# A change to a kernel

A Trainium2 kernel in raw Bass. Each change is traced through the code before it is run; then its result is given, and at the end why.

## The inputs

From the reference program:

~~~python
kernel_name = 'mk_lm_tower_d1_tok_ids768_r4_78cf5c'
~~~

The reference program's inputs, by name, type and shape:

~~~text
x: int32 [8, 512]
L0_tok_quantum_params: float32 [8000, 3, 6, 2]
L0_tok_post_w: float32 [192, 6]
L0_tok_post_b: float32 [192]
L0_attn_W_qkv: float32 [192, 576]
L0_attn_b_qkv: float32 [576]
L0_ffn_Wg: float32 [192, 8]
L0_ffn_W1: float32 [8, 192, 384]
L0_ffn_b1: float32 [8, 384]
L0_ffn_W2: float32 [8, 384, 192]
L0_ffn_b2: float32 [8, 192]
~~~

## The kernel

This version passes the check below. Parts that the changes do not touch are left out, as marked.

~~~python
import itertools
import math
from contextlib import ExitStack
import numpy as np
import concourse.bass as bass
from concourse import mybir
ALU = mybir.AluOpType
ACT = mybir.ActivationFunctionType
AX = mybir.AxisListType
F32 = mybir.dt.float32
I32 = mybir.dt.int32
U32 = mybir.dt.uint32
BF16 = mybir.dt.bfloat16
QUBITS = 6
# ... lines 15 to 21 left out
CHUNK_BATCHES = (4, 4)
def build(nc, token_ids, angles, emb_two, emb_raw, qkv_w, gate_w, up_w, down_w, out):
    P = 128
    TOKENS = token_ids.shape[0] * token_ids.shape[1]
    BATCHES, SEQ = token_ids.shape
    D = qkv_w.shape[1] // 3
    D1 = D - P
    K1 = D1 + 1
    TILES = SEQ // P
    T = TOKENS // P
    E = gate_w.shape[1]
    HID = up_w.shape[1] // E
    HC = HID // P
    SCALE = 1.0 / math.sqrt(D)
    REGION = TOKENS + P
    STEP = 4
    BLOCKS = -(-(2 * TOKENS // P + E - 1) // STEP) * STEP
    STEPS = BLOCKS // STEP
    ROWS = E * REGION + 2 * STEP * P
    RING = 4
    CHUNKS = len(CHUNK_BATCHES)
    LAST = [sum(CHUNK_BATCHES[:c + 1]) for c in range(CHUNKS)]
    TILE0 = [(LAST[c] - CHUNK_BATCHES[c]) * TILES for c in range(CHUNKS)]
    COUNT = [n * TILES for n in CHUNK_BATCHES]
    CT = max(COUNT)
    LATE = [LAST[c] - 2 for c in range(CHUNKS - 1)]
    USED = ANGLES - QUBITS
    F = P // TILES
    PU = QUBITS + 1
    UNIT = 2 * QUBITS + 3
    GATE = UNIT + 1
    SHARE, DEST = UNIT + 1, UNIT + 2
    SHIFT = QUBITS + 2
    routed = nc.dram_tensor("routed", (ROWS, F), F32, kind="Internal").ap()
    ids_view = token_ids.rearrange("b (p j) -> p b j", j=TILES)
    out_rows = out.rearrange("b s d -> (b s) d")
    out_view = out.rearrange("b (p j) d -> b p (j d)", j=TILES)
    ctx = ExitStack()
    with ctx:
        def sb(name, shape, dt=F32):
            return ctx.enter_context(nc.sbuf_tensor(name, shape, dt))
        def sem(name):
            return ctx.enter_context(nc.semaphore(name))
# ... lines 65 to 97 left out
        ev = sb("ev", [P, T, F])
        u = sb("u", [P, T, F])
        ident = sb("ident", [P, P])
        ones = sb("ones", [P, P])
        before_f = sb("before_f", [P, P])
        before = sb("before", [P, P], BF16)
# ... lines 104 to 125 left out
        m2 = sb("m2", [P, D])
# ... lines 127 to 133 left out
        var2_w = sb("var2_w", [P, TILES, GATE + E])
        form_d = sb("form_d", [F, 2, E, E])
# ... lines 136 to 142 stand in the diff
        angle_room = [angle_stages[:, :, :, :].rearrange("p a t f -> p (a t f)"), 0]
        def behind(room, pattern, **sizes):
# ... lines 145 to 148 left out
        u_rep = sb("u_rep", [P, 2, TILES, TILES, F])
        w_rep = sb("w_rep", [P, 2, TILES, TILES, F])
# ... lines 151 to 161 left out
        prob = sb("prob", [P, TILES, SEQ])
        context_t = sb("context_t", [P, P])
        rinv = sb("rinv", [P, TILES])
        at = sb("at", [P, P])
# ... lines 166 to 180 left out
        slot_e = sb("slot_e", [P, 2, TILES, E])
        slot_r = sb("slot_r", [P, 2, TILES])
        slot = sb("slot", [P, BATCHES, 2, TILES], I32)
        rows = sb("rows", [P, BATCHES, 2, TILES, F])
        a2t = sb("a2t", [P, P])
        hres = sb("hres", [P, BATCHES, TILES * D])
        count_i = sb("count_i", [P, E], I32)
        nblk_i = sb("nblk_i", [P, E], I32)
        nblk = sb("nblk", [P, E])
        cum = sb("cum", [P, 2, E])
        skip = sb("skip", [P, E])
# ... lines 192 to 194 left out
        t_i = sb("t_i", [P, 3, BLOCKS], I32)
        xb = behind(up_room_1, "p (r n f) -> p r n f", r=RING, n=STEP, f=F)
# ... lines 197 to 201 left out
        bank_a = ctx.enter_context(nc.psum_tensor("bank_a", [P, TILES, 512], F32))
        bank_b = ctx.enter_context(nc.psum_tensor("bank_b", [P, 2, 512], F32))
        bank_c = ctx.enter_context(nc.psum_tensor("bank_c", [P, 512], F32))
        bank_d = ctx.enter_context(nc.psum_tensor("bank_d", [P, 512], F32))
        ids_in = sem("ids_in")
        angles_in = [sem(f"angles_in{c}") for c in range(CHUNKS)]
# ... lines 208 to 212 left out
        const_done = sem("const_done")
# ... lines 214 to 222 left out
        centered = sem("centered")
        lift_done = sem("lift_done")
# ... lines 225 to 230 stand in the diff
        weights_done = sem("weights_done")
        m2_centered = sem("m2_centered")
# ... lines 233 to 236 left out
        up_copied = sem("up_copied")
        ev_done = sem("ev_done")
# ... lines 239 to 245 stand in the diff
        wt_done = sem("wt_done")
        wt_copied = sem("wt_copied")
        s_done = sem("s_done")
        max_done = sem("max_done")
        w_rep_done = sem("w_rep_done")
        queries_done = sem("queries_done")
        queries_copied = sem("queries_copied")
# ... lines 253 to 255 left out
        context_copied = sem("context_copied")
        pv_done = sem("pv_done")
        pu_done = sem("pu_done")
        at_done = sem("at_done")
        at_copied = sem("at_copied")
        t2_done = sem("t2_done")
        t2_copied = sem("t2_copied")
# ... lines 263 to 269 left out
        gates_done = sem("gates_done")
        a2t_done = sem("a2t_done")
        a2t_copied = sem("a2t_copied")
        h2_done = sem("h2_done")
        h2_copied = sem("h2_copied")
        slot_done = sem("slot_done")
        scattered = sem("scattered")
        h2_out = sem("h2_out")
        count_done = sem("count_done")
        table_done = sem("table_done")
        block_in = [sem(f"block_in{r}") for r in range(RING)]
# ... lines 281 to 294 left out
        def _(sp):
            sp.dma_start(ids[:, :, :], ids_view).then_inc(ids_in, 16)
            sp.dma_start(lift[:, :, :], emb_two).then_inc(small_in, 16)
            sp.dma_start(wqkv0[:, :], qkv_w[0:P, :]).then_inc(small_in, 16)
            sp.dma_start(wqkv1[:, :], qkv_w[P:D + 1, :]).then_inc(small_in, 16)
            sp.dma_start(raw[:, :], emb_raw).then_inc(small_in, 16)
            sp.dma_start(wg0[:, :], gate_w[0:P, :]).then_inc(small_in, 16)
# ... lines 302 to 314 stand in the diff
                sp.dma_start(out_view[b], hres[:, b, :]).then_inc(h2_out, 16)
            def load_block(m):
                row = sp.value_load(t_i[0:1, 0, m:m + 1], min_val=0, max_val=ROWS - P)
                sp.dma_start(xb[:, m // STEP % RING, m % STEP, :], routed[bass.ds(row, P), :]
                             ).then_inc(block_in[m // STEP % RING], 16)
            sp.sem_inc(landed, 1)
# ... lines 321 to 327 stand in the diff
                if m + RING * STEP < BLOCKS:
                    load_block(m + RING * STEP)
            sp.wait_ge(h2_out, 16 * BATCHES)
        @block.gpsimd
        def _(pool):
            steps = [0]
            def step(instruction):
                steps[0] += 1
                instruction.then_inc(pool_step, 1)
            def join():
                pool.wait_ge(pool_step, steps[0])
# ... lines 339 to 342 left out
            def gather_angles(first, last):
                for t in range(first, last):
                    b, j = divmod(t, TILES)
                    c = [b < n for n in LAST].index(True)
                    pool.indirect_dma_start(out=theta_all[:, t, :], out_offset=None, in_=angles,
                                            in_offset=bass.IndirectOffsetOnAxis(ids[:, b, j:j + 1], 0)
# ... lines 349 to 351 left out
            gather_angles(0, T)
            def rstd1(c):
                pool.wait_ge(var1_done, c + 1)
                n = COUNT[c]
                pool.tensor_tensor(rs1[:, 0:n], ve1[:, 0:n], minus_half[:, 0:n], ALU.pow).then_inc(rs1_done, 1)
# ... lines 357 to 370 stand in the diff
                pool.wait_ge(ones_done, 1)
                step(pool.affine_select(out=before_f[:, :], in_=ones[:, :], compare_op=ALU.is_gt, fill=0.0, base=0,
                                        pattern=[[1, P]], channel_multiplier=-1))
                pool.wait_ge(rows_clear, 1)
                step(pool.memset(rows[:, :, :, :, UNIT:UNIT + 1], 1.0))
# ... lines 376 to 378 left out
                join()
                step(pool.tensor_copy(blk[:, :], blk_i[:, :]))
                step(pool.tensor_copy(exp_f[:, :], exp_i[:, :]))
                step(pool.tensor_copy(before[:, :], before_f[:, :]))
# ... lines 383 to 398 stand in the diff
                first_of_expert = pool.value_load(t_i[0:1, 1, m:m + 1], min_val=1, max_val=BLOCKS + 1)
# ... lines 400 to 402 left out
                pool.indirect_dma_start(
# ... lines 404 to 406 left out
                    oob_is_err=False, compute_op=ALU.add).then_inc(added[m % STEP], 16)
        @block.vector
        def _(dve):
            steps = [0]
            def step(instruction):
                steps[0] += 1
                instruction.then_inc(dve_step, 1)
            def join():
                dve.wait_ge(dve_step, steps[0])
            def quadrants(dst, src, width, done):
                for j in range(TILES):
                    r = slice(j * F, (j + 1) * F)
                    last = dve.tensor_copy(dst[r, j, :], src[r, 0:width])
                last.then_inc(done, 1)
            step(dve.memset(half_pi[:, :], math.pi / 2))
            dve.memset(ones[:, :], 1.0).then_inc(ones_done, 1)
            step(dve.memset(form_d[:, :, :, :], 0.0))
# ... lines 424 to 431 stand in the diff
            step(dve.memset(u[:, :, PU:SHIFT + 1], 1.0))
            dve.wait_ge(ident_done, 1)
            dve.wait_ge(small_in, 16 * 6)
            step(dve.tensor_reduce(lift_sum[:, :], lift[:, :, 0:D], AX.X, ALU.add))
            join()
# ... lines 437 to 450 left out
            def reduce_angles(c):
                n = COUNT[c]
                theta = theta_all[:, TILE0[c]:TILE0[c] + n, 0:USED]
                count, near, fold = [a[:, 0:n, 0:USED] for a in (turns, turned, folded)]
                dve.wait_ge(angles_in[c], 16 * n)
                cstep(dve.tensor_scalar(count, theta, 1 / (2 * math.pi), ROUNDER, ALU.mult, ALU.add))
                cjoin()
                cstep(dve.tensor_scalar(count, count, ROUNDER, None, ALU.subtract))
                cjoin()
                cstep(dve.scalar_tensor_tensor(theta, count, -TWO_PI_HIGH, theta, ALU.mult, ALU.add))
                cjoin()
                cstep(dve.scalar_tensor_tensor(theta, count, -TWO_PI_LOW, theta, ALU.mult, ALU.add))
                cjoin()
                dve.tensor_scalar(near, theta, PI_BELOW, -PI_BELOW, ALU.min, ALU.max).then_inc(reduced, 1)
                dve.wait_ge(reduced, c + 1)
                dve.scalar_tensor_tensor(fold, near, -1.0, near, ALU.mult, ALU.max).then_inc(folded_done, 1)
# ... lines 467 to 483 left out
            def rotations(c):
                n = COUNT[c]
                r, t = of(bloch, n), of(turn, n)
                both_rows = [P, QUBITS, 2, n]
                if c > 0 and n != COUNT[c - 1]:
                    set_constants(n)
                dve.wait_ge(trig_done, 2 * c + 2)
                s0, c0 = sin_of(c, 0, 0), cos_of(c, 0, 0)
                cstep(dve.tensor_copy(r[:, :, 1:8:6], c0.unsqueeze(2).to_broadcast(both_rows)))
                cstep(dve.tensor_tensor(r[:, :, 2:5:2], s0.unsqueeze(2).to_broadcast(both_rows),
                                        cos_of(c, 0, 1).unsqueeze(2).to_broadcast(both_rows), ALU.mult))
                cstep(dve.tensor_tensor(r[:, :, 3], s0, sin_of(c, 0, 1), ALU.mult))
                cstep(dve.scalar_tensor_tensor(r[:, :, 5], s0, -1.0, sin_of(c, 0, 1), ALU.mult, ALU.mult))
                cstep(dve.tensor_scalar(of(turn_s, n), sin_of(c, 1, 0), -1.0, None, ALU.mult))
                cstep(dve.tensor_tensor(t[:, :, 0], cos_of(c, 1, 1), cos_of(c, 1, 0), ALU.mult))
                cstep(dve.tensor_scalar(t[:, :, 1], sin_of(c, 1, 1), -1.0, None, ALU.mult))
                cstep(dve.tensor_tensor(t[:, :, 2], cos_of(c, 1, 1), sin_of(c, 1, 0), ALU.mult))
# ... lines 501 to 626 left out
            def sums(c):
# ... lines 628 to 654 left out
            def expectations(c):
# ... lines 656 to 674 left out
                dve.tensor_tensor(ev[:, TILE0[c]:TILE0[c] + n, 0:QUBITS].rearrange("p t q -> p q t"), z, x,
                                  ALU.subtract).then_inc(ev_done, 1)
            circuit_parts = (rotations, matrices, strings, pairs, sums, expectations)
            set_constants(COUNT[0])
            step(dve.memset(spread0[:, :, :], 0.0))
            step(dve.memset(spread1[:, :, :], 0.0))
            step(dve.memset(pad_rows[:, :, :], 0.0))
# ... lines 682 to 690 stand in the diff
            step(dve.tensor_tensor(m2[:, :], bank_a[:, 2, 0:D], raw[:, 0:D], ALU.add))
            delta = ident[0:E, 0:E].unsqueeze(1).to_broadcast([E, E, E])
            dve.tensor_tensor(form_d[0:E, 1, :, :], bank_a[0:E, 3, 0:E].unsqueeze(2).to_broadcast([E, E, E]), delta,
                              ALU.mult).then_inc(score_spread, 1)
            join()
            step(dve.tensor_reduce(m2_sum[:, :], m2[:, :], AX.X, ALU.add))
            join()
            step(dve.tensor_scalar(m2_mean[:, :], m2_sum[:, :], 1.0 / D, None, ALU.mult))
            join()
# ... lines 700 to 706 stand in the diff
            dve.wait_ge(m2t_done, 1)
            def diagonal(tensor, m):
                a = tensor[:, :, :]
                return bass.AP(a.tensor, a.offset, [[a.ap[0][0], m], [P + GATE, E], [1, GATE]])
            dve.tensor_copy(mt0[:, :], bank_c[:, 0:P])
            dve.tensor_copy(mt1[:, :], bank_c[0:K1, P:2 * P])
# ... lines 713 to 744 stand in the diff
                scale = rs1[:, 0:n].unsqueeze(2).to_broadcast([P, n, PU])
                dve.wait_ge(rs1_done, c + 1)
                dve.tensor_tensor(u[:, tiles, 0:PU], ev[:, tiles, 0:PU], scale, ALU.mult).then_inc(u_done, 1)
                step(dve.tensor_tensor(form_s[:, 0:n, 0], form_s[:, 0:n, 0],
                                       rs1[:, 0:n].unsqueeze(2).to_broadcast([P, n, E]), ALU.mult))
# ... lines 750 to 773 stand in the diff
                dve.wait_ge(pv_done, b + 1)
                pu = bank_c[:, 0:P].rearrange("p (j f) -> p j f", f=F)[:, :, 0:E]
                step(dve.reciprocal(rinv[:, :], pu[:, :, PU]))
                join()
                dve.tensor_tensor(ev[:, b * TILES:(b + 1) * TILES, PU:UNIT], pu,
                                  rinv[:, :].unsqueeze(2).to_broadcast([P, TILES, E]), ALU.mult).then_inc(pu_done, 1)
            def shares(b):
                dve.wait_ge(gap_exp, b + 1)
                step(dve.tensor_scalar(gap_1[:, :], gap_e[:, :], 1.0, None, ALU.add))
                join()
                step(dve.reciprocal(rows[:, b, 0, :, SHARE], gap_1[:, :]))
                join()
                step(dve.tensor_tensor(rows[:, b, 1, :, SHARE], rows[:, b, 0, :, SHARE], gap_e[:, :], ALU.mult))
                join()
                step(dve.tensor_tensor(shared[:, :, :, :], mask[:, b % 2],
                                       rows[:, b, :, :, SHARE:SHARE + 1].to_broadcast([P, 2, TILES, E]), ALU.mult))
                join()
                dve.tensor_tensor(ev[:, b * TILES:(b + 1) * TILES, GATE:GATE + E], shared[:, 0], shared[:, 1], ALU.add
                                  ).then_inc(gates_done, 1)
            def slots(b):
                dve.wait_ge(rank_done, b + 1)
                rank = bank_c[:, P:P + TILES * E].rearrange("p (j e) -> p j e", e=E)
                dve.tensor_tensor(slot_e[:, :, :, :], mask[:, b % 2],
                                  rank.unsqueeze(1).to_broadcast([P, 2, TILES, E]), ALU.mult).then_inc(rank_read, 1)
                dve.wait_ge(rank_read, b + 1)
                step(dve.tensor_reduce(slot_r[:, :, :], slot_e[:, :, :, :], AX.X, ALU.add))
                join()
                dve.scalar_tensor_tensor(slot[:, b], choice[:, b % 2], float(REGION), slot_r[:, :, :],
                                         ALU.mult, ALU.add).then_inc(slot_done, 1)
            def variance2(b):
                dve.wait_ge(t2_done, b + 1)
                dve.tensor_copy(t2[:, :, :], bank_c[:, 2 * P:2 * P + TILES * (GATE + E)].rearrange("p (j f) -> p j f", j=TILES)
                                ).then_inc(t2_copied, 1)
                dve.wait_ge(t2_copied, b + 1)
                step(dve.tensor_tensor(var2_p[:, :, :], t2[:, :, 0:GATE], ev[:, b * TILES:(b + 1) * TILES, 0:GATE],
                                       ALU.mult))
                join()
                step(dve.tensor_reduce(var2_s[:, :], var2_p[:, :, :], AX.X, ALU.add))
                join()
                dve.tensor_scalar(ve2[:, :], var2_s[:, :], 1.0 / D, EPS, ALU.mult, ALU.add).then_inc(var2_done, 1)
            def route(b):
# ... lines 815 to 832 left out
            def normed(b):
                dve.wait_ge(rs2_done, b + 1)
                dve.tensor_tensor(gap_2[:, :], gap[:, :], rs2[:, :], ALU.mult).then_inc(gap_done, 1)
                step(dve.tensor_tensor(
# ... lines 837 to 879 stand in the diff
            step(dve.tensor_scalar(nblk_i[:, :], count_i[:, :], 7, None, ALU.arith_shift_right))
            join()
# ... lines 882 to 908 left out
            dve.sem_inc(table_done, 1)
            def own_expert(s):
                dve.wait_ge(block_in[s % RING], 16 * STEP * (s // RING + 1))
# ... lines 912 to 916 left out
            def weighted(m):
# ... lines 918 to 920 left out
                dve.tensor_scalar(y[:, m % STEP, :], bank_b[:, m % 2, 0:D],
                                  xb[:, m // STEP % RING, m % STEP, SHARE:SHARE + 1], None, ALU.mult).then_inc(y_done, 1)
# ... lines 923 to 932 left out
        def _(act):
            def trig(c):
                n = COUNT[c]
                if c >= 2:
                    act.wait_ge(ev_done, c - 1)
# ... lines 938 to 943 left out
            def up_copy():
                act.wait_ge(up_done, 1)
                act.copy(up_all[:, :], bank_a[:, 0, 0:HID]).then_inc(up_copied, 1)
            def keys_copy(b):
                act.wait_ge(keys_done, b + 1)
                act.copy(keys_t[:, b % 3, :], bank_d[:, :]).then_inc(keys_copied, 1)
            def wt_copy(b):
                act.wait_ge(wt_done, b + 1)
                act.copy(wt[:, b % 2, :], bank_a[:, 3, 0:P]).then_inc(wt_copied, 1)
            def queries_copy(b):
                act.wait_ge(queries_done, b + 1)
# ... lines 955 to 961 stand in the diff
            def softmax(b, h):
                act.wait_ge(st_done, 2 * b + h + 1)
                if b > 0:
                    act.wait_ge(context_done, b)
# ... lines 966 to 975 stand in the diff
                    act.wait_ge(gates_done, b)
                act.activation(gap_e[:, :], gap_2[:, :], ACT.Exp).then_inc(gap_exp, 1)
# ... lines 978 to 1012 stand in the diff
                if m >= STEP:
                    act.wait_ge(y_mm, m - STEP + 1)
                act.activation(hid[:, n, :, :], bank_a[:, 0:HC, n * P:(n + 1) * P], ACT.Gelu).then_inc(gelu_done, 1)
            def xt_copy(s):
# ... lines 1017 to 1019 left out
                act.copy(xt[:, :, :].rearrange("p n t -> p (n t)"), bank_d[:, :]).then_inc(xt_copied, 1)
# ... lines 1021 to 1029 left out
        def _(pe):
            pe.wait_ge(ident_done, 1)
            pe.wait_ge(centered, 2)
            for i in range(2):
                pe.transpose(bank_b[:, i, 0:P], lift[:, i, 0:P], ident[:, :])
                mm = pe.transpose(bank_b[0:K1, i, P:2 * P], lift[:, i, P:D + 1], ident[:, :])
            mm.then_inc(lift_done, 1)
# ... lines 1037 to 1052 left out
            pe.transpose(bank_c[0:K1, P:2 * P], m2c[:, P:D + 1], ident[:, :]).then_inc(m2t_done, 1)
# ... lines 1054 to 1057 left out
            pe.matmul(bank_d[:, GATE:GATE + E], mt1[0:D1, :], wg1[:, :], start=False, stop=True).then_inc(gram_done, 1)
            pe.wait_ge(score_spread, 2)
            pe.wait_ge(ones_done, 1)
            pe.matmul(bank_b[:, 1, 0:2 * E * E], ones[0:F, :], form_d[:, :, :, :].rearrange("p a b f -> p (a b f)"), start=True, stop=True).then_inc(score_rep, 1)
            pe.wait_ge(up_in, 32)
            for e in range(E):
                pe.matmul(bank_a[:, 0, 0:HID], spread0[:, e, :], up0[:, e, :], start=(e == 0), stop=False)
                mm = pe.matmul(bank_a[:, 0, 0:HID], spread1[:, e, :], up1[0:K1, e, :], start=False, stop=(e == E - 1))
            mm.then_inc(up_done, 1)
# ... lines 1067 to 1079 stand in the diff
                mm.then_inc(keys_done, 1)
            def factor(b):
# ... lines 1082 to 1100 stand in the diff
                mm.then_inc(queries_done, 1)
            def both_scores(bt, bs, h):
                if 0 <= bt < BATCHES:
                    pe.wait_ge(queries_copied, bt + 1)
                    if 2 * bt + h > 0:
                        pe.wait_ge(exp_done, 2 * bt + h)
# ... lines 1107 to 1112 stand in the diff
                    if 0 <= bt < BATCHES:
                        k = 2 * h + n
                        r = slice(k * F, (k + 1) * F)
                        mm = pe.matmul(bank_b[:, n, :], keys_t[r, bt % 3, k * P:(k + 1) * P], queries_t[r, :],
                                       start=True, stop=True)
                        if n == 1:
                            mm.then_inc(st_done, 1)
                    if 0 <= bs < BATCHES:
                        j = 2 * (1 - h) + n
                        r = slice(j * F, (j + 1) * F)
                        mm = pe.matmul(bank_a[:, n, :], wt[r, bs % 2, :], keys_t[r, bs % 3, :], start=True, stop=True)
                        if n == 1:
# ... lines 1125 to 1152 stand in the diff
                    pe.wait_ge(rank_read, b)
                pe.matmul(bank_c[:, 2 * P:2 * P + TILES * (GATE + E)], at[:, :],
                          var2_w[:, :, :].rearrange("p j f -> p (j f)"), start=True, stop=True).then_inc(t2_done, 1)
            def ranks(b):
                pe.wait_ge(const_done, 1)
                pe.wait_ge(mask_done, b + 1)
                pe.wait_ge(t2_copied, b + 1)
# ... lines 1160 to 1163 left out
                pe.matmul(bank_c[:, at_col:at_col + TILES * E], ones_b[:, :],
                          both[:, b, TILES:TILES + 1, :].to_broadcast([P, TILES, E]), start=False, stop=False,
                          skip_group_check=True)
                for j in range(1, TILES):
                    mm = pe.matmul(bank_c[:, at_col + j * E:at_col + TILES * E], ones_b[:, :],
                                   both[:, b, 0:TILES - j, :].rearrange("p j e -> p (j e)"), start=False,
                                   stop=(j == TILES - 1), skip_group_check=True)
# ... lines 1171 to 1212 stand in the diff
                    both_scores(BATCHES, i + 2, 1)
            pe.matmul(bank_a[:, 0, 0:E], ones_b[:, :], both[:, BATCHES, TILES, :], start=True, stop=True
                      ).then_inc(count_done, 1)
            def block_transposes(s):
# ... lines 1217 to 1219 left out
                for n in range(STEP):
                    mm = pe.transpose(bank_d[:, n * P:(n + 1) * P],
                                      xe[:, s % 2, n, :, :].rearrange("p e f -> p (e f)"), ident[:, :])
                mm.then_inc(xt_done, 1)
            def up_proj(s):
# ... lines 1225 to 1227 left out
                for c in range(HC):
                    mm = pe.matmul(bank_a[:, c, :], up_all[:, c * P:(c + 1) * P], xt[:, :, :].rearrange("p n t -> p (n t)"),
                                   start=True, stop=True)
                mm.then_inc(hid_done, 1)
            def down_proj(m):
# ... lines 1233 to 1236 left out
                for c in range(HC):
                    mm = pe.matmul(bank_b[:, m % 2, 0:D], hid[:, m % STEP, c, :], down[:, bass.ds(first + c * D, D)],
                                   start=(c == 0), stop=(c == HC - 1))
                mm.then_inc(y_mm, 1)
            pe.wait_ge(down_in, 16)
            pe.wait_ge(table_done, 1)
# ... lines 1243 to 1253 left out
def kernel(x, L0_tok_quantum_params, L0_tok_post_w, L0_tok_post_b, L0_attn_W_qkv, L0_attn_b_qkv, L0_ffn_Wg,
# ... lines 1255 to 1261 left out
    tiles = x.shape[1] // 128
# ... lines 1263 to 1297 left out
~~~

## The check

Each version is built for the chip and then run in the instruction-level simulator with its race detector on. The run must end, and the outputs must be finite and agree with the reference within bounds. A version can fail by a data race, a semaphore race, a deadlock, NaN or inf, wrong values, a read of memory that it has not written, or a refusal by the build. The simulator fills memory that was never written with NaN and refuses most reads of bytes that still belong to an earlier tile. The race detector takes semaphore waits and drains, with what follows from them, as order. Queue order serves between TensorE's matmuls and transposes, except in the row-tile case below; on another engine it does not order a compute instruction's write after an earlier compute instruction's read, whatever the distance. It also counts as data races, when nothing orders them, two engines on one PSUM bank and 32-partition quadrant, reads included; two matmuls from different row tiles of one tiling mode into one bank and quadrant; and two Pool instructions in which different Q7 cores both read or both write the same 16 partitions, the cores being counted from each operand's start partition. A wait on an engine's compute instruction covers its earlier compute instructions. Most reads of SBUF or PSUM bytes last written under another tensor's name are refused, padding included.

## Change 1, to the kernel above

~~~diff
--- before.py
+++ after.py
@@ -136,7 +136,6 @@
         form_w = sb("form_w", [P, 2, E, E])
         form_p = sb("form_p", [P, CT, 2, E, PU])
         form_s = sb("form_s", [P, CT, 2, E])
-        h2_w = sb("h2_w", [P, TILES, D])
         up_all = sb("up_all", [P, HID])
         up_room = [up0[:, :, :].rearrange("p e h -> p (e h)"), 0]
         up_room_1 = [up1[:, :, :].rearrange("p e h -> p (e h)"), 0]
@@ -225,6 +224,8 @@
         lift_copied = sem("lift_copied")
         lifted_done = sem("lifted_done")
         lifted_copied = sem("lifted_copied")
+        u_spread = sem("u_spread")
+        w_spread = sem("w_spread")
         score_done = sem("score_done")
         score_spread = sem("score_spread")
         score_rep = sem("score_rep")
@@ -239,7 +240,6 @@
         var1_done = sem("var1_done")
         rs1_done = sem("rs1_done")
         u_done = sem("u_done")
-        u_rep_done = sem("u_rep_done")
         w_done = sem("w_done")
         keys_done = sem("keys_done")
         keys_copied = sem("keys_copied")
@@ -302,13 +302,13 @@
             sp.dma_start(wg1[:, :], gate_w[P:D, :]).then_inc(small_in, 16)
             sp.dma_start(up0[:, :, :], up_w[0:P, :].rearrange("p (e h) -> p e h", e=E)).then_inc(up_in, 16)
             sp.dma_start(up1[0:K1, :, :], up_w[P:D + 1, :].rearrange("p (e h) -> p e h", e=E)).then_inc(up_in, 16)
+            sp.wait_ge(ev_done, 1)
             sp.wait_ge(pads_ready, 2)
             for e in range(E):
                 sp.dma_start(routed[e * REGION:(e + 1) * REGION, :].rearrange("(p n) f -> p n f", p=P),
                              pad_rows[:, :, :]).then_inc(pads_out, 16)
             sp.dma_start(routed[E * REGION:ROWS, :].rearrange("(p n) f -> p n f", p=P),
                          pad_rows[:, 0:2 * STEP, :]).then_inc(pads_out, 16)
-            sp.wait_ge(ev_done, 1)
             sp.dma_start(down[:, :], down_w).then_inc(down_in, 16)
             for b in range(BATCHES):
                 sp.wait_ge(h2_copied, 2 * b + 2)
@@ -321,7 +321,8 @@
             sp.wait_ge(scattered, 16 * 2 * T)
             sp.wait_ge(table_done, 1)
             for m in range(RING * STEP):
-                load_block(m)
+                if m >= STEP or m % 2 == 0:
+                    load_block(m)
             for m in range(BLOCKS):
                 sp.wait_ge(added[m % STEP], 16 * (m // STEP) + 16)
                 sp.sem_inc(landed, 1)
@@ -357,14 +358,14 @@
             def rstd2(b):
                 pool.wait_ge(var2_done, b + 1)
                 pool.tensor_tensor(rs2[:, :], ve2[:, :], minus_half[:, 0:TILES], ALU.pow).then_inc(rs2_done, 1)
-            def scatter(b):
+            def scatter(b, k):
                 pool.wait_ge(slot_done, b + 1)
+                pool.wait_ge(gates_done, b + 1)
                 hold(pool)
-                for k in range(2):
-                    for j in range(TILES):
-                        pool.indirect_dma_start(
-                            out=routed, out_offset=bass.IndirectOffsetOnAxis(slot[:, b, k, j:j + 1], 0),
-                            in_=rows[:, b, k, j, :], in_offset=None).then_inc(scattered, 16)
+                for j in range(TILES):
+                    pool.indirect_dma_start(
+                        out=routed, out_offset=bass.IndirectOffsetOnAxis(slot[:, b, k, j:j + 1], 0),
+                        in_=rows[:, b, k, j, :], in_offset=None).then_inc(scattered, 16)
             def constants():
                 step(pool.iota(blk_i[:, :], [[1, BLOCKS]], base=0, channel_multiplier=0))
                 step(pool.iota(exp_i[:, :], [[1, E]], base=0, channel_multiplier=0))
@@ -383,16 +384,16 @@
                 join()
                 pool.sem_inc(const_done, 1)
             join()
-            rstd1(0)
             constants()
+            for c in range(CHUNKS):
+                rstd1(c)
+            rstd2(0)
             pool.wait_ge(pads_out, 16 * (E + 1))
-            for i in range(BATCHES + 2):
-                if 1 <= i <= BATCHES:
-                    rstd2(i - 1)
-                if i >= 2:
-                    scatter(i - 2)
-                if i == 1:
-                    rstd1(1)
+            for b in range(BATCHES):
+                scatter(b, 0)
+                if b + 1 < BATCHES:
+                    rstd2(b + 1)
+                scatter(b, 1)
             pool.wait_ge(h2_out, 16 * BATCHES)
             pool.wait_ge(table_done, 1)
             for m in range(BLOCKS):
@@ -424,8 +425,7 @@
             step(dve.memset(ev[:, :, :], 0.0))
             step(dve.memset(u[:, :, :], 0.0))
             step(dve.memset(w[:, :, :], 0.0))
-            for weights in (var2_w, h2_w):
-                step(dve.memset(weights[:, :, :], 0.0))
+            step(dve.memset(var2_w[:, :, :], 0.0))
             join()
             step(dve.memset(ev[:, :, QUBITS:QUBITS + 1], 1.0))
             step(dve.memset(ev[:, :, UNIT:UNIT + 1], 1.0))
@@ -682,9 +682,10 @@
             dve.memset(rows[:, :, :, :, :], 0.0).then_inc(rows_clear, 1)
             step(dve.memset(ones_b[:, :], 1.0))
             step(dve.memset(both[:, 0, TILES, :], 0.0))
+            step(dve.memset(u_rep[:, :, :, :, :], 0.0))
+            step(dve.memset(w_rep[:, :, :, :, :], 0.0))
             join()
             dve.memset(pad_rows[:, :, DEST:DEST + 1].bitcast(I32), TOKENS).then_inc(pads_ready, 2)
-            reduce_angles(0)
             dve.wait_ge(lifted_done, 1)
             dve.tensor_copy(lqk0[:, :, :], bank_a[:, 0:2, 0:P])
             dve.tensor_copy(lqk1[:, :, :], bank_a[0:D1, 0:2, P:2 * P]).then_inc(lifted_copied, 1)
@@ -700,7 +701,6 @@
             dve.tensor_copy(m2c[:, D:D + 1], raw[:, D:D + 1])
             dve.tensor_scalar(m2c[:, 0:D], m2[:, :], m2_mean[:, 0:1], raw[:, D + 1:D + 2], ALU.subtract, ALU.mult
                               ).then_inc(m2_centered, 1)
-            quadrants(h2_w, m2, D, weights_done)
             dve.wait_ge(score_done, 1)
             dve.tensor_tensor(form_d[0:E, 0, :, :], bank_b[0:E, 0, 0:E].unsqueeze(2).to_broadcast([E, E, E]), delta,
                               ALU.mult).then_inc(score_spread, 1)
@@ -713,32 +713,32 @@
             dve.tensor_copy(diagonal(spread0, P), bank_c[:, 0:GATE].unsqueeze(1).to_broadcast([P, E, GATE]))
             dve.tensor_copy(diagonal(spread1, K1), bank_c[0:K1, P:P + GATE].unsqueeze(1).to_broadcast([K1, E, GATE])
                             ).then_inc(m2t_copied, 1)
-            step(dve.memset(u_rep[:, :, :, :, :], 0.0))
-            step(dve.memset(w_rep[:, :, :, :, :], 0.0))
             dve.wait_ge(gram_done, 1)
             quadrants(var2_w, bank_d, GATE + E, weights_done)
             dve.wait_ge(score_rep, 1)
             for i, scale in enumerate((SCALE, 1.0 / D)):
                 dve.tensor_scalar(form_w[:, i], bank_b[:, 1, i * E * E:(i + 1) * E * E].rearrange("p (a f) -> p a f", a=E),
                                   scale, None, ALU.mult).then_inc(weights_done, 1)
+            def form(c, i, m):
+                n = COUNT[c]
+                tiles = slice(TILE0[c], TILE0[c] + n)
+                step(dve.tensor_tensor(
+                    form_p[:, 0:n, i, 0:m], ev[:, tiles, 0:PU].unsqueeze(2).to_broadcast([P, n, m, PU]),
+                    form_w[:, i, 0:m, 0:PU].unsqueeze(1).to_broadcast([P, n, m, PU]), ALU.mult))
+                join()
+                step(dve.tensor_reduce(form_s[:, 0:n, i, 0:m], form_p[:, 0:n, i, 0:m], AX.X, ALU.add))
+                join()
             def variance1(c):
                 n = COUNT[c]
                 tiles = slice(TILE0[c], TILE0[c] + n)
                 dve.wait_ge(ev_done, c + 1)
-                step(dve.tensor_tensor(
-                    form_p[:, 0:n].rearrange("p t a b f -> p t (a b) f"),
-                    ev[:, tiles, 0:PU].unsqueeze(2).to_broadcast([P, n, 2 * E, PU]),
-                    form_w[:, :, :, 0:PU].rearrange("p a b f -> p (a b) f").unsqueeze(1).to_broadcast([P, n, 2 * E, PU]),
-                    ALU.mult))
-                join()
-                step(dve.tensor_reduce(form_s[:, 0:n].rearrange("p t a b -> p t (a b)"),
-                                       form_p[:, 0:n].rearrange("p t a b f -> p t (a b) f"), AX.X, ALU.add))
-                join()
+                form(c, 1, PU)
                 step(dve.tensor_tensor(var1_p[:, 0:n], form_s[:, 0:n, 1, 0:PU], ev[:, tiles, 0:PU], ALU.mult))
                 join()
                 step(dve.tensor_reduce(var1_s[:, 0:n], var1_p[:, 0:n], AX.X, ALU.add))
                 join()
                 dve.tensor_scalar(ve1[:, 0:n], var1_s[:, 0:n], EPS, None, ALU.add).then_inc(var1_done, 1)
+                form(c, 0, E)
             def features(c):
                 n = COUNT[c]
                 tiles = slice(TILE0[c], TILE0[c] + n)
@@ -750,24 +750,14 @@
                 join()
                 dve.tensor_tensor(w[:, tiles, 0:E], form_s[:, 0:n, 0], form_w[:, 0, :, PU].unsqueeze(1).to_broadcast([P, n, E]),
                                   ALU.add).then_inc(w_done, 1)
-                dve.wait_ge(u_done, c + 1)
-            def spread_u(b):
-                if b >= 2:
-                    dve.wait_ge(keys_done, b - 1)
-                dve.tensor_copy(u_rep[:, b % 2, :, :, 0:SHIFT + 1],
-                                u[:, b * TILES:(b + 1) * TILES, 0:SHIFT + 1].unsqueeze(2).to_broadcast(
-                                    [P, TILES, TILES, SHIFT + 1])).then_inc(u_rep_done, 1)
             def row_max(b, h):
                 dve.wait_ge(s_done, 2 * b + h + 1)
                 dve.tensor_reduce(nmax[:, b % 2, 2 * h:2 * h + 2], bank_a[:, 0:2, :], AX.X, ALU.max, negate=True
                                   ).then_inc(max_done, 1)
-            def spread_w(b):
-                dve.wait_ge(w_done, [b < n for n in LAST].index(True) + 1)
+            def spread_max(b):
+                dve.wait_ge(max_done, 2 * b + 2)
                 if b >= 2:
                     dve.wait_ge(queries_done, b - 1)
-                dve.tensor_copy(w_rep[:, b % 2, :, :, 0:E],
-                                w[:, b * TILES:(b + 1) * TILES, 0:E].unsqueeze(2).to_broadcast([P, TILES, TILES, E]))
-                dve.wait_ge(max_done, 2 * b + 2)
                 dve.tensor_copy(w_rep[:, b % 2, :, :, SHIFT],
                                 nmax[:, b % 2, :].unsqueeze(2).to_broadcast([P, TILES, TILES])).then_inc(w_rep_done, 1)
             def context(b):
@@ -837,43 +827,48 @@
                     rows[:, b, :, :, 0:UNIT], ev[:, b * TILES:(b + 1) * TILES, 0:UNIT].unsqueeze(1).to_broadcast(
                         [P, 2, TILES, UNIT]),
                     rs2[:, :].unsqueeze(1).unsqueeze(3).to_broadcast([P, 2, TILES, UNIT]), ALU.mult))
+            def ring(*parts):
+                for part in parts:
+                    part(1)
+            reduce_angles(0)
             for part in circuit_parts:
                 part(0)
             variance1(0)
+            reduce_angles(1)
             features(0)
-            dve.wait_ge(const_done, 1)
             for i in range(-2, BATCHES + 2):
-                if i + 2 < BATCHES and i != 2:
-                    spread_u(i + 2)
+                if i == 2:
+                    features(1)
+                    dve.wait_ge(const_done, 1)
+                if i >= 2:
+                    variance2(i - 2)
+                    route(i - 2)
+                if i == -2:
+                    ring(rotations, matrices)
+                if i == -1:
+                    ring(strings)
+                if i == 0:
+                    ring(pairs, sums)
                 if 1 <= i <= BATCHES:
                     context(i - 1)
-                if i >= 2:
-                    shares(i - 2)
-                    slots(i - 2)
                 if 0 <= i + 1 < BATCHES:
                     row_max(i + 1, 1)
-                    spread_w(i + 1)
-                if 1 <= i <= BATCHES:
-                    variance2(i - 1)
-                    route(i - 1)
-                    normed(i - 1)
-                if i == -2:
-                    reduce_angles(1)
-                if i == -1:
-                    rotations(1)
-                    matrices(1)
-                if i == 0:
-                    strings(1)
-                    pairs(1)
+                    spread_max(i + 1)
+                if i == 2:
+                    normed(0)
+                if i >= 2:
+                    slots(i - 2)
+                if i == 2:
+                    shares(0)
                 if i == 1:
-                    sums(1)
-                    expectations(1)
-                    variance1(1)
-                if i == 2:
-                    features(1)
-                    spread_u(4)
+                    ring(expectations)
                 if i + 2 < BATCHES:
                     row_max(i + 2, 0)
+                if i == 1:
+                    variance1(1)
+                if i > 2:
+                    normed(i - 2)
+                    shares(i - 2)
             dve.wait_ge(count_done, 1)
             step(dve.tensor_scalar(count_i[:, :], bank_a[:, 0, 0:E], float(P - 1), None, ALU.add))
             join()
@@ -955,7 +950,7 @@
                 act.copy(queries_t[:, :], bank_d[:, :]).then_inc(queries_copied, 1)
             def at_copy(b):
                 act.wait_ge(at_done, b + 1)
-                act.copy(at[:, :], bank_a[:, 3, 0:P]).then_inc(at_copied, 1)
+                act.copy(at[:, :], bank_a[:, 2, 0:P]).then_inc(at_copied, 1)
             def a2t_copy(b):
                 act.wait_ge(a2t_done, b + 1)
                 act.copy(a2t[:, :], bank_a[:, 3, 0:P]).then_inc(a2t_copied, 1)
@@ -966,10 +961,27 @@
                 act.activation(prob[:, 2 * h:2 * h + 2, :], bank_b[:, :, :], ACT.Exp).then_inc(exp_done, 1)
             def context_copy(b):
                 act.wait_ge(context_done, b + 1)
-                act.copy(context_t[:, :], bank_d[:, 0:P]).then_inc(context_copied, 1)
+                act.copy(context_t[:, :], bank_c[:, 0:P]).then_inc(context_copied, 1)
             def h2_copy(b, h):
                 act.wait_ge(h2_done, 2 * b + h + 1)
-                act.copy(hres[:, b, 2 * h * D:2 * (h + 1) * D], bank_a[:, 2, 0:2 * D]).then_inc(h2_copied, 1)
+                act.copy(hres[:, b, 2 * h * D:2 * (h + 1) * D].rearrange("p (n d) -> p n d", n=2),
+                         bank_a[:, 2:4, 0:D]).then_inc(h2_copied, 1)
+            def chunk_of(b):
+                return [b < n for n in LAST].index(True)
+            def spread_u(b):
+                act.wait_ge(u_done, chunk_of(b) + 1)
+                if b >= 2:
+                    act.wait_ge(keys_done, b - 1)
+                act.copy(u_rep[:, b % 2, :, :, 0:SHIFT + 1],
+                         u[:, b * TILES:(b + 1) * TILES, 0:SHIFT + 1].unsqueeze(2).to_broadcast(
+                             [P, TILES, TILES, SHIFT + 1])).then_inc(u_spread, 1)
+            def spread_w(b):
+                act.wait_ge(w_done, chunk_of(b) + 1)
+                if b >= 2:
+                    act.wait_ge(queries_done, b - 1)
+                act.copy(w_rep[:, b % 2, :, :, 0:E],
+                         w[:, b * TILES:(b + 1) * TILES, 0:E].unsqueeze(2).to_broadcast([P, TILES, TILES, E])
+                         ).then_inc(w_spread, 1)
             def gap_exponent(b):
                 act.wait_ge(gap_done, b + 1)
                 if b > 0:
@@ -978,35 +990,48 @@
             act.wait_ge(dve_step, 1)
             act.activation(gelu_ahead[:, :], half_pi[:, 0:1], ACT.Sin)
             trig(0)
+            up_copy()
+            spread_u(0)
             trig(1)
-            up_copy()
-            for i in range(-2, BATCHES + 2):
+            for i in range(-2, BATCHES + 4):
                 late = i in LATE
                 if 0 <= i < BATCHES:
                     queries_copy(i)
+                if 4 <= i:
+                    h2_copy(i - 4, 0)
+                if 1 <= i <= BATCHES:
+                    context_copy(i - 1)
+                if 4 <= i:
+                    h2_copy(i - 4, 1)
+                if -2 < i < BATCHES - 2 and not late:
+                    spread_u(i + 2)
+                if 0 <= i + 1 < BATCHES:
+                    spread_w(i + 1)
+                if 0 <= i < BATCHES:
+                    softmax(i, 0)
                 if i + 2 < BATCHES and not late:
                     wt_copy(i + 2)
-                if 0 <= i < BATCHES:
-                    softmax(i, 0)
+                    keys_copy(i + 2)
                 if 1 <= i <= BATCHES:
                     at_copy(i - 1)
-                if i >= 2:
-                    a2t_copy(i - 2)
-                    h2_copy(i - 2, 0)
-                if i + 2 < BATCHES and not late:
-                    keys_copy(i + 2)
+                if i == 2:
+                    gap_exponent(0)
                 if 0 <= i < BATCHES:
                     softmax(i, 1)
-                if i >= 2:
-                    h2_copy(i - 2, 1)
-                if 1 <= i <= BATCHES:
-                    gap_exponent(i - 1)
-                if 0 <= i < BATCHES:
-                    context_copy(i)
+                if 2 < i < BATCHES + 2:
+                    gap_exponent(i - 2)
+                if 3 <= i < BATCHES + 3:
+                    a2t_copy(i - 3)
                 if late:
                     wt_copy(i + 2)
+                    spread_u(i + 2)
                     keys_copy(i + 2)
             act.activation(gelu_ahead[:, :], half_pi[:, 0:1], ACT.Gelu)
+            act.wait_ge(scattered, 16 * 2 * T)
+            act.wait_ge(table_done, 1)
+            for m in range(1, STEP, 2):
+                row = act.value_load(t_i[0:1, 0, m:m + 1], min_val=0, max_val=ROWS - P)
+                act.dma_start(xb[:, 0, m, :], routed[bass.ds(row, P), :]).then_inc(block_in[0], 16)
             def gelu(m):
                 s, n = divmod(m, STEP)
                 act.wait_ge(hid_done, s + 1)
@@ -1067,13 +1092,11 @@
             def flat(tensor, b):
                 return tensor[:, b * TILES:(b + 1) * TILES, :].rearrange("p j f -> p (j f)")
             def keys(b):
-                pe.wait_ge(u_rep_done, b + 1)
+                pe.wait_ge(u_spread, b + 1)
                 if b == 1:
                     pe.wait_ge(keys_copied, 1)
                 if b >= 2:
                     pe.wait_ge(queries_copied, b - 1)
-                if b - 2 in LATE:
-                    pe.wait_ge(context_copied, b - 1)
                 for j in range(TILES):
                     mm = pe.transpose(bank_d[:, j * P:(j + 1) * P],
                                       u_rep[:, b % 2, j, :, :].rearrange("p g f -> p (g f)"), ident[:, :])
@@ -1082,19 +1105,13 @@
                 pe.wait_ge(w_done, [b < n for n in LAST].index(True) + 1)
                 if b > 0:
                     pe.wait_ge(wt_copied, b)
-                if b >= 4:
-                    pe.wait_ge(at_copied, b - 3 + (b - 2 in LATE))
-                if b > 4 or b - 2 in LATE and b == 4:
-                    pe.wait_ge(a2t_copied, b - 4 + (b - 2 in LATE))
+                if b >= 6:
+                    pe.wait_ge(h2_copied, 2 * (b - 5))
                 pe.transpose(bank_a[:, 3, 0:P], flat(w, b), ident[:, :]).then_inc(wt_done, 1)
             def queries(b):
+                pe.wait_ge(w_spread, b + 1)
                 pe.wait_ge(w_rep_done, b + 1)
-                if b == 0:
-                    pe.wait_ge(keys_copied, 2)
-                if b > 0:
-                    pe.wait_ge(context_copied, b)
-                if b - 1 in LATE:
-                    pe.wait_ge(keys_copied, b + 2)
+                pe.wait_ge(keys_copied, min(b + 2, BATCHES))
                 for j in range(TILES):
                     mm = pe.transpose(bank_d[:, j * P:(j + 1) * P],
                                       w_rep[:, b % 2, j, :, :].rearrange("p g f -> p (g f)"), ident[:, :])
@@ -1107,6 +1124,8 @@
                 if 0 <= bs < BATCHES:
                     pe.wait_ge(keys_copied, bs + 1)
                     pe.wait_ge(wt_copied, bs + 1)
+                    if bs == 0:
+                        pe.wait_ge(up_copied, 1)
                     if 2 * bs + 1 - h > 0:
                         pe.wait_ge(max_done, 2 * bs + 1 - h)
                 for n in range(2):
@@ -1125,28 +1144,25 @@
                             mm.then_inc(s_done, 1)
             def context(b):
                 pe.wait_ge(exp_done, 2 * b + 2)
-                if b in LATE:
-                    pe.wait_ge(queries_copied, b + 1)
-                elif b + 2 < BATCHES:
-                    pe.wait_ge(keys_copied, b + 3)
+                if b > 0:
+                    pe.wait_ge(context_copied, b)
+                    pe.wait_ge(t2_copied, b)
                 for k in range(TILES):
                     for j in range(TILES):
-                        mm = pe.matmul(bank_d[j * F:(j + 1) * F, 0:P], u[:, b * TILES + k, :], prob[:, k, j * P:(j + 1) * P],
-                                       start=(k == 0), stop=(k == TILES - 1), skip_group_check=True)
+                        mm = pe.matmul(bank_c[j * F:(j + 1) * F, 0:P], u[:, b * TILES + k, :],
+                                       prob[:, k, j * P:(j + 1) * P], start=(k == 0), stop=(k == TILES - 1),
+                                       skip_group_check=True)
                 mm.then_inc(context_done, 1)
             def merged(b):
                 pe.wait_ge(context_copied, b + 1)
-                if b > 0:
-                    pe.wait_ge(t2_copied, b)
                 pe.transpose(bank_c[:, 0:P], context_t[:, :], ident[:, :]).then_inc(pv_done, 1)
             def a_transpose(b):
                 pe.wait_ge(pu_done, b + 1)
-                pe.wait_ge(wt_copied, min(b + 4 - (b + 1 in LATE), BATCHES))
                 if b > 0:
                     pe.wait_ge(at_copied, b)
-                if b >= 2:
-                    pe.wait_ge(a2t_copied, b - 1)
-                pe.transpose(bank_a[:, 3, 0:P], flat(ev, b), ident[:, :]).then_inc(at_done, 1)
+                if b >= 3:
+                    pe.wait_ge(h2_copied, 2 * (b - 2))
+                pe.transpose(bank_a[:, 2, 0:P], flat(ev, b), ident[:, :]).then_inc(at_done, 1)
             def gram(b):
                 pe.wait_ge(at_copied, b + 1)
                 if b > 0:
@@ -1171,42 +1187,46 @@
                 mm.then_inc(rank_done, 1)
             def a2_transpose(b):
                 pe.wait_ge(gates_done, b + 1)
-                pe.wait_ge(at_copied, min(b + 2, BATCHES))
+                pe.wait_ge(wt_copied, min(b + 6, BATCHES))
                 if b > 0:
-                    pe.wait_ge(a2t_copied, b)
+                    pe.wait_ge(h2_copied, 2 * b)
                 pe.transpose(bank_a[:, 3, 0:P], flat(ev, b), ident[:, :]).then_inc(a2t_done, 1)
             def residual(b, h):
                 pe.wait_ge(a2t_copied, b + 1)
+                pe.wait_ge(at_copied, min(b + 3, BATCHES))
+                pe.wait_ge(wt_copied, min(b + 6, BATCHES))
                 if 2 * b + h > 0:
                     pe.wait_ge(h2_copied, 2 * b + h)
                 for n in range(2):
-                    mm = pe.matmul(bank_a[:, 2, n * D:(n + 1) * D], a2t[:, :], h2_w[:, 2 * h + n, :], start=True, stop=True)
+                    r = slice((2 * h + n) * F, (2 * h + n + 1) * F)
+                    mm = pe.matmul(bank_a[:, 2 + n, 0:D], a2t[r, :], m2[r, :], start=True, stop=True)
                 mm.then_inc(h2_done, 1)
-            pe.wait_ge(weights_done, 4)
-            for i in range(-2, BATCHES + 2):
+            pe.wait_ge(weights_done, 3)
+            for i in range(-2, BATCHES + 4):
                 late = i in LATE
                 if 0 <= i < BATCHES:
                     queries(i)
+                if 4 <= i:
+                    residual(i - 4, 0)
+                if 1 <= i <= BATCHES:
+                    context(i - 1)
+                if 4 <= i:
+                    residual(i - 4, 1)
+                both_scores(i, i + 1, 0)
                 if 1 <= i <= BATCHES:
                     merged(i - 1)
                 if i + 2 < BATCHES and not late:
                     factor(i + 2)
-                both_scores(i, i + 1, 0)
+                    keys(i + 2)
                 if 1 <= i <= BATCHES:
                     a_transpose(i - 1)
-                if i >= 2:
+                if 2 <= i < BATCHES + 2:
                     ranks(i - 2)
-                    a2_transpose(i - 2)
-                    residual(i - 2, 0)
+                both_scores(i, BATCHES if late else i + 2, 1)
                 if 1 <= i <= BATCHES:
                     gram(i - 1)
-                if i + 2 < BATCHES and not late:
-                    keys(i + 2)
-                both_scores(i, BATCHES if late else i + 2, 1)
-                if i >= 2:
-                    residual(i - 2, 1)
-                if 0 <= i < BATCHES:
-                    context(i)
+                if 3 <= i < BATCHES + 3:
+                    a2_transpose(i - 3)
                 if late:
                     factor(i + 2)
                     keys(i + 2)
~~~

### Trace

1. The diff, in order.
- `h2_w` is dropped. `u_spread`, `w_spread` are added and `u_rep_done` goes.
- SP waits `ev_done` before the pad stores, and skips the loads of blocks 1 and 3.
- Pool: `scatter(b, k)` adds a `gates_done` wait; `constants()` runs first; rstd1, rstd2 and scatter are reordered.
- DVE: the memsets of `u_rep`, `w_rep` move; variance is split by `form`; `spread_u` and the w half leave; the loop is reordered.
- ACT: `at_copy` reads bank_a 2, `context_copy` reads bank_c, `h2_copy` reads banks 2:4; two spreads and two block loads are added.
- PE: `context` goes to bank_c, `a_transpose` to bank_a 2, residuals to banks 2 and 3 by row tiles; the loop runs to 11 and `weights_done` is 3.

2. Sizes. Four tiles of 128 fill 512 columns, so TILES = 4, F = 32. BATCHES = 8, LAST = [4, 8], LATE = [2]. PU = 7, UNIT = 15, SHIFT = 8, GATE = 16. `ev[..., PU:UNIT]` takes E columns, so E = 8. `weights_done` now gets one increment from `quadrants(var2_w...)` and two from the scales: 3, as awaited.

3. Does the residual compute the same? `quadrants` copied `src[r, 0:width]` to `dst[r, j, :]`, so the product over `h2_w[:, j]` used only rows r of m2. `a2t[r, :]` with `m2[r, :]` is that sum, on legal row starts 0, 32, 64, 96. m2 is written by DVE before `weights_done` 3. Output `0:D` fits a bank, since 2D formerly fitted one. Values hold.

4. Do row tiles collide? The pair n = 0, 1 uses row tiles 2h, 2h+1 in banks 2 and 3, different banks. Between h = 0 and h = 1, `pe.wait_ge(h2_copied, 2 * b + h)` intervenes. The scores' row tiles write bank_a 0, 1 and bank_b. No pair shares a bank unordered.

5. bank_a 3, by iteration. i=3: factor(5), then a2_transpose(0), waiting wt_copied 6. i=4: residual(0,0) waits a2t_copied 1 and wt_copied 6; factor(6) waits h2_copied 2; a2_transpose(1) waits wt_copied 7 and h2_copied 2. i=5: residual(1) waits a2t_copied 2; factor(7) waits h2_copied 4. i=10: a2_transpose(7) waits h2_copied 14, which is residuals 0..6. Every handover waits for the reader.

6. bank_a 2. a_transpose(0) follows pu_done 1, after DVE's reading of `bank_a[:, 2, 0:D]`. residual(0,0) waits at_copied 3, that is transpose 2 from i=3. a_transpose(3) at i=4 waits h2_copied 2; a_transpose(7) at i=8 waits h2_copied 10, residuals 0..4. At i=9 residual(5) waits at_copied 8. Ordered throughout.

7. bank_c now has three engines. context(b) waits context_copied b and t2_copied b; gram(b-1) before it waited rank_read b-1, and a_transpose(b-1) waited pu_done b. So DVE has no read left while ACT's `context_copy` reads. merged waits context_copied; DVE's pu read ends in pu_done, awaited by a_transpose before ranks; gram waits rank_read. The Trainium skill states that two engines reading one bank and quadrant collide too; these waits exclude that. First use: DVE's last bank_c copies precede weights_done 3.

8. Could context's `start` clear an open rank group's bits? The PSUM page of the Trainium skill says the clear covers bank and quadrant. ranks(i-2) runs whole between merged(i-1) and gram(i-1); ranks(7) follows gram(7), whose start cleared the bank. No group is open across a clear.

9. bank_d: keys(1) waits keys_copied 1; queries(0) waits 2; keys(2) waits queries_copied 1; queries(2) waits keys_copied 4; late keys(4) waits queries_copied 3; queries(3) waits keys_copied 5. queries(7) is preceded by both_scores(6), waiting queries_copied 7. Alternation is kept.

10. Spreads on ACT. u_rep and w_rep zeros precede u_done and w_done on DVE, so the waits cover them. Reuse waits keys_done b-1 and queries_done b-1, matching depth 2. ACT writes w_rep columns 0:8, DVE column 8: disjoint, and `queries` waits both. nmax reuse: `spread_max(b+1)` waits a row_max issued after `spread_max(b)`, which covers that read.

11. Is there a cycle? Start: reduce_angles(1) precedes features(0) on DVE, and ACT's spread_u(0) precedes trig(1); rotations(1) comes later, so trig_done 4 arrives. i=1: context(0) needs exp_done 2, merged needs ACT's copy before softmax(1,0), a_transpose(0) needs DVE's context(0). i=2: DVE variance2(0) has gram(0), rs2 from Pool, slots(0) has ranks(0); ACT's gap_exponent(0) needs only normed(0); softmax(2,1) follows. Late factor(4) has features(1), whose rs1_done 2 Pool gives before any scatter.

12. i=4: PE residual(0,0), context(3), residual(0,1) against ACT h2_copy(0,0), context_copy(3), h2_copy(0,1): the same order. i=8: gram(7) waits rank_read 7 from slots(6), before normed(6) on DVE. i=9: gap_exponent(7) then a2t_copy(6); i=11 ends with h2_copy(7). No wait points at something behind itself.

13. Pool: scatter(0,0), rstd2(1), scatter(0,1). rstd2(1) needs variance2(1) at DVE i=3, which does not need scatter(0,1). gates_done b+1 follows normed and shares, so both k rows are written. rs2 is rewritten only after var2_done b+2, past normed(b). ve1 and rs1 are likewise fenced by rs1_done 1 and var1_done 2. const_done is awaited before DVE writes rows.

14. DVE write after read: `form` joins after its product and its reduce; i = 0 and i = 1 are disjoint. features(0)'s reading of form_s is followed by many joins before variance1(1). slots reads `choice` after a join on a later instruction. folded is rewritten after trig_done 2.

15. Block loads: SP takes 0, 2, 4..15, ACT 1 and 3. block_in[0] still reaches 64 only with all four, and own_expert(0) waits 64. ACT waits scattered and table_done. up_proj reads xt, which ACT copies after the last h2_copy, so banks 2 and 3 are free.

16. The riskiest new access is `context_copy` in bank_c beside DVE; `pe.wait_ge(t2_copied, b)`, with gram's rank_read and a_transpose's pu_done, closes it. Left-out lines (`hold`, `route`) are not shown to change. The forecast is a pass.

Verdict before the run: it passes the check (chance of passing: 83 in 100).

### Result

The version passed the check. It also gave the right result on a Trainium2 chip.

## Why change 1 passed

A near version failed with a semaphore race:

~~~text
SemaphoreRace: Activation (I-4022) waits for semaphore $173 h2_out >= 16, which can be met by SP (I-74) (incremented it to 16) and also by SP (I-80) (incremented it to 64): on hardware the wait may pass after either.
~~~

From that version to this one:

~~~diff
--- before.py
+++ after.py
@@ -40,5 +40,4 @@
     ROWS = E * REGION + 2 * STEP * P
     RING = 4
-    HELD = 4
     CHUNKS = len(CHUNK_BATCHES)
     LAST = [sum(CHUNK_BATCHES[:c + 1]) for c in range(CHUNKS)]
@@ -184,5 +183,5 @@
         rows = sb("rows", [P, BATCHES, 2, TILES, F])
         a2t = sb("a2t", [P, P])
-        hres = sb("hres", [P, HELD, TILES * D])
+        hres = sb("hres", [P, BATCHES, TILES * D])
         count_i = sb("count_i", [P, E], I32)
         nblk_i = sb("nblk_i", [P, E], I32)
@@ -314,5 +313,5 @@
             for b in range(BATCHES):
                 sp.wait_ge(h2_copied, 2 * b + 2)
-                sp.dma_start(out_view[b], hres[:, b % HELD, :]).then_inc(h2_out, 16)
+                sp.dma_start(out_view[b], hres[:, b, :]).then_inc(h2_out, 16)
             def load_block(m):
                 row = sp.value_load(t_i[0:1, 0, m:m + 1], min_val=0, max_val=ROWS - P)
@@ -966,7 +965,5 @@
             def h2_copy(b, h):
                 act.wait_ge(h2_done, 2 * b + h + 1)
-                if b >= HELD and h == 0:
-                    act.wait_ge(h2_out, 16 * (b - HELD + 1))
-                act.copy(hres[:, b % HELD, 2 * h * D:2 * (h + 1) * D].rearrange("p (n d) -> p n d", n=2),
+                act.copy(hres[:, b, 2 * h * D:2 * (h + 1) * D].rearrange("p (n d) -> p n d", n=2),
                          bank_a[:, 2:4, 0:D]).then_inc(h2_copied, 1)
             def chunk_of(b):
~~~

The fragile place is the output staging beside the rewritten `h2_copy`. The kernel gives each batch its own slot, `hres = sb("hres", [P, BATCHES, TILES * D])`, and the copy writes `hres[:, b, ...]`. No slot is reused, so ACT never needs to know whether a store has finished reading. The waits printed on `h2_out` ask for `16 * BATCHES` = 128, all that eight stores of 16 can give, so only the full set meets them.

The near version held four slots and put `act.wait_ge(h2_out, 16 * (b - HELD + 1))` before a reuse. For b = 4 that asks for 16, the value in the message, so I-4022 is likely that wait. SP issues the stores without waiting for one another. Stores 0 to 3 may all be in flight, while store 4 needs `h2_copied` 10, behind the waiting copy. I-74 is likely store 0 and I-80, reaching 64, store 3. The value 16 therefore does not identify store 0.

The rule comes from the message, and the DMA page of the Trainium skill supports it: DMAs in flight that share a semaphore can fill the count with one another's early engine completions. The copy could then overwrite a slot still being read. The near version on a chip: not run.

The trace in hindsight. The forecast was right. Steps 5, 6 and 7 decided most: recounted, the handovers of bank_a 2 and 3 and bank_c hold, for example `h2_copied` 10 for a_transpose(7) and 14 for a2_transpose(7). Steps 11 and 12 found no cycle, and the run agrees.

The trace never examined `hres` or `h2_out`, where the near version broke, although the change rewrites that copy. Step 15 did check the analogous sum, 64 on `block_in[0]` from four loads.

Step 14's claim on `choice` leans on the left-out body of `route`, step 15's on `up_proj` on left-out waits, and step 16 on `hold` and `route` not changing. The pass settles these doubts for the check, and the correct chip result was reported separately.

To carry over. When a change rewrites a copy into a staging buffer drained by DMAs that share one semaphore, check whether any wait leaves uncounted a store whose increment is ordered neither after the wait nor after the increments that it counts; a slot per store removes the need for such a wait.
